# A change to a kernel

A Trainium2 kernel in Tile for eight cores. Each change is traced through the code before it is run; then its result is given, and at the end why.

## The kernel

This version passes the check below. Lines that stand in the diff are not repeated here, as marked.

~~~python
import numpy as np
import concourse.bass as bass
import concourse.tile as tile
from concourse import mybir
F32 = mybir.dt.float32
BF16 = mybir.dt.bfloat16
AF = mybir.ActivationFunctionType
OP = mybir.AluOpType
AX = mybir.AxisListType
H = 16
Q = 56
KV = 1500
NB = 2
ROWS = ("core_a", "core_b", "hbm")
GROUP = [list(range(8))]
def input_shard_spec():
    return {
        "x": (ROWS, None, None),
        "ctx_1024": (ROWS, None, None),
    }
def kernel(tc: tile.TileContext, ins: dict, outs: list) -> None:
    nc = tc.nc
    ins = {k: v[tuple(slice(None) for _ in v.shape)] for k, v in ins.items()}
    out = outs[0][:, :, :]
    pe, act, dve, pool = nc.tensor, nc.scalar, nc.vector, nc.gpsimd
    ident_d = nc.inline_tensor(np.eye(128, dtype=np.float32))
    with (
# ... lines 28 to 35 stand in the diff
            return W.tile(shape, dt, name=name)
        ctxn = wt("ctxn", [128, NB, 12, 130])
        wk = wt("wk", [128, H * 128])
        wv = wt("wv", [128, H * 128])
        wq = wt("wq", [128, 2, H * 128])
# ... lines 41 to 96 stand in the diff
            pool.affine_select(
                out=mask[64 * b : 64 * b + 64, :],
                in_=mask[64 * b : 64 * b + 64, :],
                pattern=[[-1, Q]],
                compare_op=OP.is_ge,
                fill=-3.0e38,
                base=0,
                channel_multiplier=1,
            )
        epsk = wt("epsk", [128, 1], F32)
        dve.memset(epsk[:], 128.0 * 1e-5)
        eps1 = wt("eps1", [128, 1], F32)
        dve.memset(eps1[:], 1e-5)
        g2 = wt("g2", [128, 1], F32)
        dve.tensor_mul(g2[:], gg[:, 0:1], gg[:, 1:2])
        bf = wt("bf", [128, 3, 2], F32)
# ... lines 113 to 130 stand in the diff
                        qk_ps[:, 2 * i + m, :],
                        lhsT=w_[:, c, 8 * m : 8 * m + 8, :],
                        rhs=xT[:, c, :],
                        start=(c == 0),
                        stop=(c == 1),
                    )
        qT = wt("qT", [128, 2, 128])
        kT = wt("kT", [128, 2, 128])
        for m in range(2):
            dve.tensor_scalar(qT[:, m, :], qk_ps[:, m, :], bf[:, 0, m : m + 1], 0.25, op0=OP.add, op1=OP.mult)
            dve.tensor_scalar(kT[:, m, :], qk_ps[:, 2 + m, :], bf[:, 1, m : m + 1], None, op0=OP.add)
        kbd = wt("kbd", [128, 2, NB, 8, Q])
        for m in range(2):
            for b in range(NB):
                pool.tensor_mul(
                    kbd[:, m, b],
                    kT[:, m, 64 * b : 64 * b + Q].unsqueeze(1).to_broadcast([128, 8, Q]),
                    bd8[:].unsqueeze(2).to_broadcast([128, 8, Q]),
# ... lines 149 to 161 stand in the diff
                v_ps[:].rearrange("p (g r d) -> p g r d", g=8, r=2),
                bd2[:].unsqueeze(1).unsqueeze(3).to_broadcast([112, 8, 2, 16]),
            )
# ... lines 165 to 171 stand in the diff
                    lhsT=qT[:, m, 64 * b : 64 * b + 64],
                    rhs=kbd[:, m, b],
                    start=True,
                    stop=True,
                )
            dve.tensor_add(
                s_sb[:, 8 * m : 8 * m + 8, :],
                s_ps[:],
                mask[:].unsqueeze(1).to_broadcast([128, 8, Q]),
# ... lines 181 to 199 stand in the diff
                    y_ps[64 * b : 64 * b + 64, 32 * g : 32 * g + 32],
                    lhsT=pT[:, g, 64 * b : 64 * b + 64],
                    rhs=vbd[b][:, g],
                    start=True,
                    stop=True,
                )
        y = wt("y", [128, H, 16])
# ... lines 207 to 219 stand in the diff
        def layernorm(r, dst, p0, n):
            st = S.tile([128, 6], F32, name="st", tag="st")
            mv = S.tile([128, 2], F32, name="mv", tag="mv")
            rstd = S.tile([128, 1], F32, name="rstd", tag="rstd")
            sl = slice(p0, p0 + n)
            dve.bn_stats(st[sl], r)
            dve.bn_aggr(mv[sl], st[sl])
            lt = S.tile([128, 1], F32, name="lt", tag="lt")
            act.activation(lt[sl], mv[sl, 1:2], AF.Ln, bias=eps1[sl])
            act.activation(rstd[sl], lt[sl], AF.Exp, scale=-0.5)
            dve.tensor_scalar(dst, r, mv[sl, 0:1], rstd[sl], op0=OP.subtract, op1=OP.mult)
        r1 = wt("r1", [128, 256], F32)
        dve.tensor_add(r1[:], o_ps[:], x_in[:])
        x1 = wt("x1", [128, 256], F32)
# ... lines 234 to 240 stand in the diff
        for c in range(2):
            dve.tensor_copy(
                x1T[:, c], x1t_ps[:, c, :].rearrange("p (b q) -> p b q", b=NB)[:, :, 0:Q]
# ... lines 244 to 257 stand in the diff
                    pe.matmul(
                        q_ps[:, i, :],
                        lhsT=wq[:, c, 128 * h : 128 * h + 128],
                        rhs=x1T[:, c],
                        start=(c == 0),
                        stop=(c == 1),
# ... lines 264 to 270 stand in the diff
            qh = S.tile([128, 4, NB * Q], BF16, name="qh", tag="qh")
            dve.scalar_tensor_tensor(
                qh[:].rearrange("p a b -> p (a b)"),
                q_ps[:].rearrange("p a b -> p (a b)"),
                g2[:],
                rq[:],
# ... lines 277 to 283 stand in the diff
                dve.tensor_copy(qp[:, b, 4 * g : 4 * g + 4, :], qp_ps[:, :, b, :])
# ... lines 285 to 460 stand in the diff
            cc.remote_dma_broadcast_einops(every[:], final[:], remote_sem=recv, repeat="R p f -> S p R f")
            cc.wait_inc(recv, 16, acquire=[every[:]])
        o4 = out.rearrange("(r b) i e -> b i r e", b=NB)
        for b in range(NB):
            nc.sync.dma_start(o4[b], every[64 * b : 64 * b + Q])
~~~

## The check

Each version is built for the chip and then run in the instruction-level simulator with its race detector on. The run must end, and the outputs must be finite and agree with the reference within bounds. A version can fail by a data race, a semaphore race, a deadlock, NaN or inf, wrong values, a read of memory that it has not written, or a refusal by the build. The simulator fills memory that was never written with NaN and refuses most reads of bytes that still belong to an earlier tile. Tile gives a tile its slot at its first write; tiles of one tag take their slots in the order in which the code first writes them, while other ready work may be reordered; a deadlock over slots is found when the kernel is built.

## Change 1, to the kernel above

~~~diff
--- before.py
+++ after.py
@@ -28,8 +28,8 @@
         nc.allow_low_precision(reason="0/1 tables"),
         tc.sbuf_pool(name="w", bufs=1) as W,
         tc.sbuf_pool(name="work", bufs=2) as S,
-        tc.psum_pool(name="kp", bufs=2) as KP,
-        tc.psum_pool(name="av", bufs=3) as AV,
+        tc.psum_pool(name="kp", bufs=5) as KP,
+        tc.psum_pool(name="av", bufs=2) as AV,
         tc.psum_pool(name="ss", bufs=1) as SSP,
     ):
         def wt(name, shape, dt=BF16):
@@ -41,56 +41,66 @@
         wo = wt("wo", [128, H, 256])
         p1n = wt("p1n", [128, 8, 256])
         p2n = wt("p2n", [128, 2, 1024])
-        sq_w = wt("sq_w", [128, 2, H, 16])
-        sk_w = wt("sk_w", [128, 2, H, 16])
-        sv_w = wt("sv_w", [128, 2, H, 16])
+        sq_w = wt("sq_w", [128, H, 2, 16])
+        sk_w = wt("sk_w", [128, H, 2, 16])
+        sv_w = wt("sv_w", [128, H, 2, 16])
         so_w = wt("so_w", [128, 2, 256])
         x_in = wt("x_in", [128, 256])
         bqkv = wt("bqkv", [128, 3, 2])
         gg = wt("gg", [128, 2])
         rows = wt("rows", [1, 256 + 1024 + 256])
-        ctx = ins["ctx_1024"]
+        act.preload_act_table_set("natural_log_exp_and_others")
         dve.memset(x_in[:], 0.0)
-        for b in range(NB):
-            nc.sync.dma_start(ctxn[0:125, b, :, 0:128], ctx[b].rearrange("(p t) c -> p t c", t=12))
-            if b == 0:
-                nc.sync.dma_start(wk[:], ins["L0_xattn_Wk"])
-        for b in range(NB):
-            nc.scalar.dma_start(x_in[64 * b : 64 * b + Q, :], ins["x"][b])
-        for w_, nm in ((sq_w, "L0_attn_Wq"), (sk_w, "L0_attn_Wk"), (sv_w, "L0_attn_Wv")):
-            for c in range(2):
-                nc.gpsimd.dma_start(
-                    w_[:, c], ins[nm][:, 128 * c : 128 * c + 128, :].rearrange("h p d -> p h d")
-                )
+        cx = [ins["ctx_1024"][b].rearrange("(p t) c -> p t c", t=12) for b in range(NB)]
+        def ld_ctx(eng, b, k):
+            eng.dma_start(ctxn[0:125, b, 4 * k : 4 * k + 4, 0:128], cx[b][:, 4 * k : 4 * k + 4, :])
+        def ld_row(eng, nm, a, n):
+            eng.dma_start(rows[:, a : a + n], ins[nm].rearrange("(o e) -> o e", o=1))
+        sp = nc.sync
+        ld_ctx(sp, 0, 0)
+        sp.dma_start(wk[:, 0:1024], ins["L0_xattn_Wk"][:, 0:1024])
+        for b in range(NB):
+            act.dma_start(x_in[64 * b : 64 * b + Q, :], ins["x"][b])
+        for w_, nm, eng in (
+            (sq_w, "L0_attn_Wq", act),
+            (sk_w, "L0_attn_Wk", pool),
+            (sv_w, "L0_attn_Wv", pool),
+        ):
+            eng.dma_start(w_[:], ins[nm].rearrange("h (p j) d -> p h j d", j=2))
+        ld_ctx(sp, 0, 1)
+        sp.dma_start(wk[:, 1024:2048], ins["L0_xattn_Wk"][:, 1024:2048])
         for i, nm in enumerate(("L0_attn_bq", "L0_attn_bk", "L0_attn_bv")):
-            nc.gpsimd.dma_start(
+            pool.dma_start(
                 bqkv[:, i, :], ins[nm].rearrange("h d -> (h d)").rearrange("(c p) -> p c", p=128)
             )
-        nc.sync.dma_start(so_w[:], ins["L0_attn_Wo"].rearrange("(c p) e -> p c e", p=128))
-        nc.gpsimd.dma_start(rows[:, 0:256], ins["L0_attn_bo"].rearrange("(o e) -> o e", o=1))
-        nc.gpsimd.dma_start(rows[:, 256:1280], ins["L0_ffn_proj1_bias"].rearrange("(o e) -> o e", o=1))
-        nc.gpsimd.dma_start(rows[:, 1280:1536], ins["L0_ffn_proj2_bias"].rearrange("(o e) -> o e", o=1))
-        nc.gpsimd.dma_start(gg[:, 0:1], ins["L0_xattn_gq"].rearrange("(p o) -> p o", o=1))
-        nc.gpsimd.dma_start(gg[:, 1:2], ins["L0_xattn_gk"].rearrange("(p o) -> p o", o=1))
-        nc.sync.dma_start(wq[:], ins["L0_xattn_Wq"].rearrange("(c p) n -> p c n", p=128))
-        nc.sync.dma_start(wv[:], ins["L0_xattn_Wv"])
-        nc.sync.dma_start(wo[:], ins["L0_xattn_Wo"].rearrange("(h p) e -> p h e", p=128))
-        nc.sync.dma_start(p1n[:], ins["L0_ffn_proj1"].rearrange("(j p) e -> p j e", p=128))
-        nc.sync.dma_start(p2n[:], ins["L0_ffn_proj2"].rearrange("(c p) n -> p c n", p=128))
-        ident_f = wt("ident_f", [128, 128], F32)
+        ld_ctx(sp, 0, 2)
+        sp.dma_start(so_w[:], ins["L0_attn_Wo"].rearrange("(c p) e -> p c e", p=128))
+        sp.dma_start(wq[:], ins["L0_xattn_Wq"].rearrange("(c p) n -> p c n", p=128))
+        ld_row(pool, "L0_attn_bo", 0, 256)
+        pool.dma_start(gg[:, 0:1], ins["L0_xattn_gq"].rearrange("(p o) -> p o", o=1))
+        pool.dma_start(gg[:, 1:2], ins["L0_xattn_gk"].rearrange("(p o) -> p o", o=1))
+        for k in range(3):
+            ld_ctx(sp, 1, k)
+        ld_row(pool, "L0_ffn_proj1_bias", 256, 1024)
+        ld_row(pool, "L0_ffn_proj2_bias", 1280, 256)
+        sp.dma_start(p1n[:], ins["L0_ffn_proj1"].rearrange("(j p) e -> p j e", p=128))
+        sp.dma_start(p2n[:], ins["L0_ffn_proj2"].rearrange("(c p) n -> p c n", p=128))
+        sp.dma_start(wv[:], ins["L0_xattn_Wv"])
+        sp.dma_start(wo[:], ins["L0_xattn_Wo"].rearrange("(h p) e -> p h e", p=128))
+        def band(t, n, width):
+            pool.memset(t, 1.0)
+            for base, cm, st in ((0, 1, -width), (width - 1, -1, width)):
+                pool.affine_select(
+                    out=t, in_=t, pattern=[[st, n]], compare_op=OP.is_ge, fill=0.0, base=base, channel_multiplier=cm
+                )
         ident = wt("ident", [128, 128])
-        nc.sync.dma_start(ident_f[:], ident_d[:, :])
-        dve.tensor_copy(ident[:], ident_f[:])
+        band(ident[:], 128, 1)
         ones = wt("ones", [128, 128])
         dve.memset(ones[:], 1.0)
         bd8 = wt("bd8", [128, 8])
-        dve.tensor_reduce(
-            bd8[:], ident_f[:].rearrange("p (h d) -> p h d", d=16), axis=AX.X, op=OP.add
-        )
+        band(bd8[:], 8, 16)
         bd2 = wt("bd2", [112, 2])
-        dve.tensor_reduce(
-            bd2[:], ident_f[0:112, 0:112].rearrange("p (h d) -> p h d", d=56), axis=AX.X, op=OP.add
-        )
+        band(bd2[:], 2, 56)
         mask = wt("mask", [128, Q], F32)
         pool.memset(mask[:], 0.0)
         for b in range(NB):
@@ -113,18 +123,24 @@
         dve.tensor_copy(bf[:], bqkv[:])
         for b in range(NB):
             pool.memset(ctxn[0:125, b, :, 128:129], 1.0)
+        x2b = wt("x2b", [128, 256])
+        pool.memset(x2b[:], 0.0)
+        x2 = wt("x2", [128, 256], F32)
+        pool.memset(x2[:], 0.0)
         def rsqrt(dst, src, bias, scale=1.0, pre=None):
             tmp = S.tile([dst.shape[0], int(np.prod(dst.shape[1:]))], F32, name="ln_tmp", tag="ln_tmp")
             t = tmp[:]
             act.activation(t, src, AF.Ln, bias=bias, scale=scale)
             act.activation(dst, t, AF.Exp, scale=-0.5)
         xT = wt("xT", [128, 2, 128])
-        tp = AV.tile([128, 2, 128], BF16, name="tp", tag="av")
+        tp = KP.tile([128, 2, 128], BF16, name="tp", tag="kp")
         for c in range(2):
-            pe.transpose(tp[:, c, :], x_in[:, 128 * c : 128 * c + 128], ident[:])
+            pe.transpose(tp[:, c, :], x_in[:].rearrange("t (p j) -> t j p", j=2)[:, c, :], ident[:])
         dve.tensor_copy(xT[:], tp[:])
-        qk_ps = AV.tile([128, 4, 128], F32, name="qk_ps", tag="av")
-        for i, w_ in enumerate((sq_w, sk_w)):
+        qk_ps = KP.tile([128, 4, 128], F32, name="qk_ps", tag="kp")
+        for i, raw in enumerate((sq_w, sk_w)):
+            w_ = wt(f"qkw{i}", [128, 2, H, 16])
+            dve.tensor_copy(w_[:], raw[:].rearrange("p h j d -> p j h d"))
             for m in range(2):
                 for c in range(2):
                     pe.matmul(
@@ -149,13 +165,13 @@
                 )
         vbd = []
         for b in range(NB):
-            v_ps = AV.tile([112, 256], F32, name="v_ps", tag="av")
+            v_ps = KP.tile([112, 256], F32, name="v_ps", tag="kp")
             for c in range(2):
                 xd = S.tile([128, 2, Q], BF16, name="xd", tag="xd", bufs=4)
                 pool.tensor_copy(
                     xd[:], xT[:, c, 64 * b : 64 * b + Q].unsqueeze(1).to_broadcast([128, 2, Q])
                 )
-                pe.matmul(v_ps[:], lhsT=xd[:], rhs=sv_w[:, c], start=(c == 0), stop=(c == 1))
+                pe.matmul(v_ps[:], lhsT=xd[:], rhs=sv_w[:, :, c, :], start=(c == 0), stop=(c == 1))
             vb = wt(f"vbd{b}", [112, 8, 2, 16])
             dve.tensor_mul(
                 vb[:],
@@ -165,7 +181,7 @@
             vbd.append(vb)
         s_sb = wt("s_sb", [128, H, Q], F32)
         for m in range(2):
-            s_ps = AV.tile([128, 8, Q], F32, name="s_ps", tag="av")
+            s_ps = KP.tile([128, 8, Q], F32, name="s_ps", tag="kp")
             for b in range(NB):
                 pe.matmul(
                     s_ps[64 * b : 64 * b + 64],
@@ -181,19 +197,19 @@
             )
         mx = wt("mx", [128, H], F32)
         dve.tensor_reduce(mx[:], s_sb[:], axis=AX.X, op=OP.max)
-        dve.tensor_sub(s_sb[:], s_sb[:], mx[:].unsqueeze(2).to_broadcast([128, H, Q]))
+        pool.tensor_sub(s_sb[:], s_sb[:], mx[:].unsqueeze(2).to_broadcast([128, H, Q]))
         prob = wt("prob", [128, H, Q])
         act.activation(prob[:], s_sb[:], AF.Exp)
         sm = wt("sm", [128, H], F32)
         dve.tensor_reduce(sm[:], prob[:], axis=AX.X, op=OP.add)
         rs = wt("rs", [128, H], F32)
         dve.reciprocal(rs[:], sm[:])
-        pt_ps = AV.tile([112, 8, 128], BF16, name="pt_ps", tag="av")
+        pt_ps = KP.tile([112, 8, 128], BF16, name="pt_ps", tag="kp")
         for g in range(8):
             pe.transpose(pt_ps[:, g, :], prob[:, 2 * g : 2 * g + 2, :], ident[:])
         pT = wt("pTs", [112, 8, 128])
         act.copy(pT[:], pt_ps[:])
-        y_ps = AV.tile([128, 256], F32, name="y_ps", tag="av")
+        y_ps = KP.tile([128, 256], F32, name="y_ps", tag="kp")
         for b in range(NB):
             for g in range(8):
                 pe.matmul(
@@ -207,13 +223,13 @@
         dve.tensor_mul(
             y[:], y_ps[:].rearrange("p (h d) -> p h d", h=H), rs[:].unsqueeze(2).to_broadcast([128, H, 16])
         )
-        yt_ps = AV.tile([128, 2, 128], BF16, name="yt_ps", tag="av")
+        yt_ps = KP.tile([128, 2, 128], BF16, name="yt_ps", tag="kp")
         yT = wt("yT", [128, 2, 128])
         for m in range(2):
             pe.transpose(yt_ps[:, m, :], y[:, 8 * m : 8 * m + 8, :], ident[:])
         for m in range(2):
             dve.tensor_scalar(yT[:, m, :], yt_ps[:, m, :], bf[:, 2, m : m + 1], None, op0=OP.add)
-        o_ps = AV.tile([128, 256], F32, name="o_ps", tag="av")
+        o_ps = KP.tile([128, 256], F32, name="o_ps", tag="kp")
         for m in range(2):
             pe.matmul(o_ps[:], lhsT=yT[:, m, :], rhs=so_w[:, m, :], start=(m == 0), stop=False)
         pe.matmul(o_ps[:], lhsT=ones[0:1, :], rhs=rows[:, 0:256], start=False, stop=True)
@@ -234,7 +250,7 @@
         layernorm(r1[:], x1[:], 0, 128)
         x1b = wt("x1b", [128, 256])
         pool.tensor_copy(x1b[:], x1[:])
-        x1t_ps = AV.tile([128, 2, 128], BF16, name="x1t_ps", tag="av")
+        x1t_ps = KP.tile([128, 2, 128], BF16, name="x1t_ps", tag="kp")
         for c in range(2):
             pe.transpose(x1t_ps[:, c, :], x1b[:, 128 * c : 128 * c + 128], ident[:])
         x1T = wt("x1T", [128, 2, NB, Q])
@@ -244,14 +260,14 @@
             )
         wkT = wt("wkT", [128, H, 128])
         for g in range(2):
-            t_ps = AV.tile([128, 8, 128], BF16, name="t_ps", tag="av")
+            t_ps = KP.tile([128, 8, 128], BF16, name="t_ps", tag="kp")
             for i in range(8):
                 h = 8 * g + i
                 pe.transpose(t_ps[:, i, :], wk[:, 128 * h : 128 * h + 128], ident[:])
             dve.tensor_copy(wkT[:, 8 * g : 8 * g + 8, :], t_ps[:])
         qp = wt("qp", [128, NB, H, Q])
         for g in range(4):
-            q_ps = AV.tile([128, 4, NB * Q], F32, name="q_ps", tag="av")
+            q_ps = KP.tile([128, 4, NB * Q], F32, name="q_ps", tag="kp")
             for i in range(4):
                 h = 4 * g + i
                 for c in range(2):
@@ -264,7 +280,7 @@
                     )
             qs = S.tile([128, 4 * NB * Q], BF16, name="qs", tag="qs")
             act.activation(qs[:], q_ps[:].rearrange("p a b -> p (a b)"), AF.Square)
-            m_ps = AV.tile([128, 4 * NB * Q], F32, name="m_ps", tag="av")
+            m_ps = KP.tile([128, 4 * NB * Q], F32, name="m_ps", tag="kp")
             pe.matmul(m_ps[:], lhsT=ones[:], rhs=qs[:], start=True, stop=True)
             rq = S.tile([128, 4 * NB * Q], F32, name="rq", tag="rq")
             rsqrt(rq[:], m_ps[:], eps1[:], scale=1.0 / 128)
@@ -277,7 +293,7 @@
                 op0=OP.mult,
                 op1=OP.mult,
             )
-            qp_ps = AV.tile([128, 4, NB, Q], F32, name="qp_ps", tag="av")
+            qp_ps = KP.tile([128, 4, NB, Q], F32, name="qp_ps", tag="kp")
             for i in range(4):
                 pe.matmul(qp_ps[:, i], lhsT=wkT[:, 4 * g + i, :], rhs=qh[:, i, :], start=True, stop=True)
             for b in range(NB):
@@ -285,176 +301,225 @@
         ctxT = wt("ctxT", [128, NB, KV + 4])
         for b in range(NB):
             pool.memset(ctxT[:, b, KV : KV + 4], 0.0)
-            for g in range(2):
-                c_ps = KP.tile([128, 6, 128], BF16, name="c_ps", tag="kp")
-                for i in range(6):
-                    pe.transpose(c_ps[:, i, 0:125], ctxn[0:125, b, 6 * g + i, 0:128], ident[0:125, 0:125])
-                dst = ctxT[:, b, 750 * g : 750 * g + 750].rearrange("p (t k) -> p t k", t=6)
-                if g == 0:
-                    dve.tensor_copy(dst, c_ps[:, :, 0:125])
-                else:
-                    act.copy(dst, c_ps[:, :, 0:125])
-        def ffn_weights():
-            p1T = wt("p1T", [128, 2, 1024])
-            p2T = wt("p2T", [128, 8, 256])
-            for c in range(2):
-                t_ps = AV.tile([128, 8, 128], BF16, name="t_ps", tag="av")
-                for j in range(8):
-                    pe.transpose(t_ps[:, j, :], p1n[:, j, 128 * c : 128 * c + 128], ident[:])
-                dve.tensor_copy(p1T[:, c, :], t_ps[:].rearrange("p a b -> p (a b)"))
-                t_ps = AV.tile([128, 8, 128], BF16, name="t_ps", tag="av")
-                for j in range(8):
-                    pe.transpose(t_ps[:, j, :], p2n[:, c, 128 * j : 128 * j + 128], ident[:])
-                dve.tensor_copy(p2T[:, :, 128 * c : 128 * c + 128], t_ps[:])
-            return p1T, p2T
-        p1T, p2T = ffn_weights()
+        def ctx_transpose(b, k):
+            c_ps = KP.tile([128, 4, 128], BF16, name="c_ps", tag="kp")
+            for i in range(4):
+                pe.transpose(c_ps[:, i, 0:125], ctxn[0:125, b, 4 * k + i, 0:128], ident[0:125, 0:125])
+            dst = ctxT[:, b, 500 * k : 500 * k + 500].rearrange("p (t k) -> p t k", t=4)
+            if k == 1:
+                act.copy(dst, c_ps[:, :, 0:125])
+            else:
+                dve.tensor_copy(dst, c_ps[:, :, 0:125])
+        p1T = wt("p1T", [128, 2, 1024])
+        p2T = wt("p2T", [128, 8, 256])
+        def ffn_weights(c):
+            t_ps = KP.tile([128, 8, 128], BF16, name="t_ps", tag="kp")
+            for j in range(8):
+                pe.transpose(t_ps[:, j, :], p1n[:, j, 128 * c : 128 * c + 128], ident[:])
+            act.copy(p1T[:, c, :], t_ps[:].rearrange("p a b -> p (a b)"))
+            t_ps = KP.tile([128, 8, 128], BF16, name="t_ps", tag="kp")
+            for j in range(8):
+                pe.transpose(t_ps[:, j, :], p2n[:, c, 128 * j : 128 * j + 128], ident[:])
+            dve.tensor_copy(p2T[:, :, 128 * c : 128 * c + 128], t_ps[:])
         ss_ps = SSP.tile([128, 6, 4, H], F32, name="ss_ps")
         rk = wt("rk", [128, 6, 4, H], F32)
         final = wt("final", [128, 256])
+        LAG = 6
         def norms(blk):
             b, o = blk // 3, 500 * (blk % 3)
-            for hp in range(8):
-                k_ps = KP.tile([128, 2, 512], F32, name="k_ps", tag="kp")
-                for i in range(2):
-                    h = 2 * hp + i
+            sqs = {}
+            def reduce(h):
+                for t in range(4):
                     pe.matmul(
-                        k_ps[:, i, 0:503],
-                        lhsT=wk[:, 128 * h : 128 * h + 128],
-                        rhs=ctxT[:, b, o : o + 503],
+                        ss_ps[:, blk, t, h : h + 1],
+                        lhsT=sqs[h][:, 125 * t : 125 * t + 128],
+                        rhs=ones[:, 0:1],
                         start=True,
                         stop=True,
                     )
-                sq = S.tile([128, 2, 504], BF16, name="sq", tag="sq", bufs=4)
-                if hp % 8 in (2, 5, 7):
-                    kc = S.tile([128, 2, 504], BF16, name="kc", tag="kc", bufs=3)
-                    dve.tensor_copy(kc[:, :, 0:503], k_ps[:, :, 0:503])
-                    pool.tensor_mul(sq[:, :, 0:503], kc[:, :, 0:503], kc[:, :, 0:503])
+            for h in range(H):
+                k_ps = KP.tile([128, 512], F32, name="k_ps", tag="kp")
+                pe.matmul(
+                    k_ps[:, 0:503],
+                    lhsT=wk[:, 128 * h : 128 * h + 128],
+                    rhs=ctxT[:, b, o : o + 503],
+                    start=True,
+                    stop=True,
+                )
+                sq = S.tile([128, 504], BF16, name="sq", tag="sq", bufs=10)
+                if h % 5 in (1, 3):
+                    kc = S.tile([128, 504], BF16, name="kc", tag="kc", bufs=4)
+                    dve.tensor_copy(kc[:, 0:503], k_ps[:, 0:503])
+                    pool.tensor_mul(sq[:, 0:503], kc[:, 0:503], kc[:, 0:503])
                 else:
-                    act.activation(sq[:, :, 0:503], k_ps[:, :, 0:503], AF.Square)
-                for i in range(2):
-                    for t in range(4):
-                        pe.matmul(
-                            ss_ps[:, blk, t, 2 * hp + i : 2 * hp + i + 1],
-                            lhsT=sq[:, i, 125 * t : 125 * t + 128],
-                            rhs=ones[:, 0:1],
-                            start=True,
-                            stop=True,
-                        )
+                    act.activation(sq[:, 0:503], k_ps[:, 0:503], AF.Square)
+                sqs[h] = sq
+                if h >= LAG:
+                    reduce(h - LAG)
+                yield
+            for h in range(H - LAG, H):
+                reduce(h)
             rsqrt(
                 rk[:, blk].rearrange("p a b -> p (a b)"),
                 ss_ps[:, blk].rearrange("p a b -> p (a b)"),
                 epsk[:],
             )
+            yield
         def attend(blk, av):
             b, o = blk // 3, 500 * (blk % 3)
+            def weighted(tt, pr):
+                for i in range(7):
+                    w_ = pr[0:125, 128 * i : 128 * i + 128]
+                    if i < 6:
+                        parts = [(av[i // 3], 129 * (i % 3), 0, 129)]
+                    else:
+                        parts = [(av[0], 387, 0, 125), (av[1], 387, 125, 129)]
+                    for a_, at, lo, hi in parts:
+                        pe.matmul(
+                            a_[:, at : at + hi - lo],
+                            lhsT=w_,
+                            rhs=ctxn[0:125, b, tt, lo:hi],
+                            start=(tt == 0 and i % 3 == 0 and i < 6),
+                            stop=(tt == 11),
+                            skip_group_check=True,
+                        )
+            last = None
             for t in range(4):
                 tt = 4 * (blk % 3) + t
-                s_ps = KP.tile([128, H, 64], F32, name="st_ps", tag="kp")
+                sc = S.tile([128, H, Q], F32, name="sc", tag="sc", bufs=3)
                 for g in range(2):
+                    s_ps = KP.tile([128, 8, Q], F32, name="st_ps", tag="kp")
                     pe.matmul(
-                        s_ps[:, 8 * g : 8 * g + 8, 0:Q],
+                        s_ps[:],
                         lhsT=ctxT[:, b, o + 125 * t : o + 125 * t + 128],
                         rhs=qp[:, b, 8 * g : 8 * g + 8, :],
                         start=True,
                         stop=True,
                     )
-                sc = S.tile([128, H, Q], F32, name="sc", tag="sc", bufs=3)
-                dve.tensor_mul(
-                    sc[:], s_ps[:, :, 0:Q], rk[:, blk, t, :].unsqueeze(2).to_broadcast([128, H, Q])
-                )
-                pr = S.tile([128, H * Q], BF16, name="pr", tag="pr", bufs=3)
+                    dve.tensor_mul(
+                        sc[:, 8 * g : 8 * g + 8],
+                        s_ps[:],
+                        rk[:, blk, t, 8 * g : 8 * g + 8].unsqueeze(2).to_broadcast([128, 8, Q]),
+                    )
+                pr = S.tile([128, H * Q], BF16, name="pr", tag="pr", bufs=4)
                 act.activation(pr[:], sc[:].rearrange("p a b -> p (a b)"), AF.Exp)
-                for i in range(7):
-                    pe.matmul(
-                        av[i // 3][:, 129 * (i % 3) : 129 * (i % 3) + 129],
-                        lhsT=pr[0:125, 128 * i : 128 * i + 128],
-                        rhs=ctxn[0:125, b, tt, 0:129],
-                        start=(tt == 0 and i % 3 == 0),
-                        stop=(tt == 11),
-                        skip_group_check=True,
-                    )
-        def tail(b, av):
+                if last is not None:
+                    weighted(*last)
+                last = (tt, pr)
+                yield
+            weighted(*last)
+            yield
+        def values(b, av):
             p0 = 64 * b
             rows_ = slice(p0, p0 + Q)
+            an = S.tile([128, 7, 128], BF16, name="an", tag="an")
+            rd = S.tile([128, 7], F32, name="rd", tag="rd", bufs=2)
+            v = [a_[:, 0:387].rearrange("p (n c) -> p n c", c=129) for a_ in av]
+            for k in range(2):
+                dve.reciprocal(rd[:, 3 * k : 3 * k + 3], v[k][:, :, 128])
+            dve.reciprocal(rd[:, 6:7], av[1][:, 390:391])
+            for k in range(2):
+                dve.tensor_mul(
+                    an[:, 3 * k : 3 * k + 3, :],
+                    v[k][:, :, 0:128],
+                    rd[:, 3 * k : 3 * k + 3].unsqueeze(2).to_broadcast([128, 3, 128]),
+                )
+            act.activation(an[:, 6, 0:125], av[0][:, 387:512], AF.Copy, scale=rd[:, 6:7])
+            act.activation(an[:, 6, 125:128], av[1][:, 387:390], AF.Copy, scale=rd[:, 6:7])
             at_ps = KP.tile([128, 7, 128], BF16, name="at_ps", tag="kp")
-            an = S.tile([128, 7, 128], BF16, name="an", tag="an")
-            for k in range(3):
-                n = 3 if k < 2 else 1
-                v = av[k][:, 0 : 129 * n].rearrange("p (n c) -> p n c", c=129)
-                rd = S.tile([128, 3], F32, name="rd", tag="rd", bufs=3)
-                dve.reciprocal(rd[:, 0:n], v[:, :, 128])
-                dve.tensor_mul(
-                    an[:, 3 * k : 3 * k + n, :],
-                    v[:, :, 0:128],
-                    rd[:, 0:n].unsqueeze(2).to_broadcast([128, n, 128]),
-                )
             for i in range(7):
                 pe.transpose(at_ps[:, i, :], an[:, i, :], ident[:])
             aT = S.tile([128, H * Q], BF16, name="aT", tag="aT")
-            act.copy(aT[:], at_ps[:].rearrange("p a b -> p (a b)"))
-            ot_ps = KP.tile([128, H, 64], F32, name="ot_ps", tag="kp")
-            for h in range(H):
-                pe.matmul(
-                    ot_ps[:, h, 0:Q],
-                    lhsT=wv[:, 128 * h : 128 * h + 128],
-                    rhs=aT[:, Q * h : Q * h + Q],
-                    start=True,
-                    stop=True,
-                )
+            af = at_ps[:].rearrange("p a b -> p (a b)")
+            act.copy(aT[:, 0:448], af[:, 0:448])
+            dve.tensor_copy(aT[:, 448:896], af[:, 448:896])
             oT = S.tile([128, H, Q], BF16, name="oT", tag="oT")
-            dve.tensor_copy(oT[:, 0:8], ot_ps[:, 0:8, 0:Q])
-            act.copy(oT[:, 8:16], ot_ps[:, 8:16, 0:Q])
-            xo_ps = AV.tile([128, 256], F32, name="xo_ps", tag="av")
+            for g in range(2):
+                ot_ps = KP.tile([128, 8, Q], F32, name="ot_ps", tag="kp")
+                for i in range(8):
+                    h = 8 * g + i
+                    pe.matmul(
+                        ot_ps[:, i, :],
+                        lhsT=wv[:, 128 * h : 128 * h + 128],
+                        rhs=aT[:, Q * h : Q * h + Q],
+                        start=True,
+                        stop=True,
+                    )
+                if g == 0:
+                    dve.tensor_copy(oT[:, 0:8], ot_ps[:])
+                else:
+                    act.copy(oT[:, 8:16], ot_ps[:])
+            xo_ps = KP.tile([128, 256], F32, name="xo_ps", tag="kp")
             for h in range(H):
                 pe.matmul(xo_ps[rows_], lhsT=oT[:, h, :], rhs=wo[:, h, :], start=(h == 0), stop=(h == 15))
             r2 = S.tile([128, 256], F32, name="r2", tag="r2")
             dve.tensor_add(r2[rows_], xo_ps[rows_], x1[rows_])
-            x2 = S.tile([128, 256], F32, name="x2", tag="x2")
             layernorm(r2[rows_], x2[rows_], p0, Q)
-            x2b = S.tile([128, 256], BF16, name="x2b", tag="x2b")
             dve.tensor_copy(x2b[rows_], x2[rows_])
-            xt_ps = AV.tile([128, 2, 64], BF16, name="xt_ps", tag="av")
+        def ffn():
+            xt_ps = KP.tile([128, 2, 128], BF16, name="xt_ps", tag="kp")
             for c in range(2):
-                pe.transpose(
-                    xt_ps[:, c, 0:Q], x2b[rows_, 128 * c : 128 * c + 128], ident[rows_, p0 : p0 + Q]
-                )
-            x2T = S.tile([128, 2, Q], BF16, name="x2T", tag="x2T")
-            dve.tensor_copy(x2T[:], xt_ps[:, :, 0:Q])
-            h_ps = KP.tile([128, 8, 64], F32, name="h_ps", tag="kp")
+                pe.transpose(xt_ps[:, c, :], x2b[:, 128 * c : 128 * c + 128], ident[:])
+            x2T = wt("x2T", [128, 2, 128])
+            dve.tensor_copy(x2T[:], xt_ps[:])
+            hT = wt("hT", [128, 8, 128])
+            for g in range(2):
+                h_ps = KP.tile([128, 4, 128], F32, name="h_ps", tag="kp")
+                for i in range(4):
+                    j = 4 * g + i
+                    pe.matmul(
+                        h_ps[:, i, :],
+                        lhsT=rows[:, 256 + 128 * j : 256 + 128 * j + 128],
+                        rhs=ones[0:1, :],
+                        start=True,
+                        stop=False,
+                    )
+                    for c in range(2):
+                        pe.matmul(
+                            h_ps[:, i, :],
+                            lhsT=p1T[:, c, 128 * j : 128 * j + 128],
+                            rhs=x2T[:, c, :],
+                            start=False,
+                            stop=(c == 1),
+                        )
+                act.activation(hT[:, 4 * g : 4 * g + 4, :], h_ps[:], AF.Gelu)
+            f_ps = KP.tile([128, 256], F32, name="f_ps", tag="kp")
+            pe.matmul(f_ps[:], lhsT=ones[0:1, :], rhs=rows[:, 1280:1536], start=True, stop=False)
             for j in range(8):
-                for c in range(2):
-                    pe.matmul(
-                        h_ps[:, j, 0:Q],
-                        lhsT=p1T[:, c, 128 * j : 128 * j + 128],
-                        rhs=x2T[:, c, :],
-                        start=(c == 0),
-                        stop=False,
-                    )
-                pe.matmul(
-                    h_ps[:, j, 0:Q],
-                    lhsT=rows[:, 256 + 128 * j : 256 + 128 * j + 128],
-                    rhs=ones[0:1, 0:Q],
-                    start=False,
-                    stop=True,
-                )
-            hT = S.tile([128, 8, Q], BF16, name="hT", tag="hT")
-            act.activation(hT[:], h_ps[:, :, 0:Q], AF.Gelu)
-            f_ps = AV.tile([128, 256], F32, name="f_ps", tag="av")
-            for j in range(8):
-                pe.matmul(f_ps[rows_], lhsT=hT[:, j, :], rhs=p2T[:, j, :], start=(j == 0), stop=False)
-            pe.matmul(f_ps[rows_], lhsT=ones[0:1, 0:Q], rhs=rows[:, 1280:1536], start=False, stop=True)
+                pe.matmul(f_ps[:], lhsT=hT[:, j, :], rhs=p2T[:, j, :], start=False, stop=(j == 7))
             r3 = S.tile([128, 256], F32, name="r3", tag="r3")
-            dve.tensor_add(r3[rows_], f_ps[rows_], x2[rows_])
-            layernorm(r3[rows_], final[rows_], p0, Q)
-        pool.memset(final[:], 0.0)
-        for b in range(NB):
-            av = None
-            for k in range(3):
-                norms(3 * b + k)
-            av = [AV.tile([128, 512], F32, name=f"av{k}", tag="av") for k in range(3)]
-            for k in range(3):
-                attend(3 * b + k, av)
-            tail(b, av)
+            dve.tensor_add(r3[:], f_ps[:], x2[:])
+            layernorm(r3[:], final[:], 0, 128)
+        def run(*gens):
+            for g in gens:
+                for _ in g:
+                    pass
+        def weave(slow, fast):
+            fast = iter(fast)
+            for _ in slow:
+                for _ in range(3):
+                    next(fast, None)
+            for _ in fast:
+                pass
+        for k in range(3):
+            ctx_transpose(0, k)
+            run(norms(k))
+        ctx_transpose(1, 0)
+        run(norms(3))
+        for c in range(2):
+            ffn_weights(c)
+        ctx_transpose(1, 1)
+        ctx_transpose(1, 2)
+        av = [AV.tile([128, 512], F32, name=f"av{k}", tag="av") for k in range(2)]
+        weave(attend(0, av), norms(4))
+        weave(attend(1, av), norms(5))
+        run(attend(2, av))
+        av2 = [AV.tile([128, 512], F32, name=f"av{k}", tag="av") for k in range(2)]
+        values(0, av)
+        for k in range(3):
+            run(attend(3 + k, av2))
+        values(1, av2)
+        ffn()
         every = wt("every", [128, 8, 256])
         with tc.collective(replica_groups=GROUP, shared_outs=[every[:]], sems=1) as cc:
             (recv,) = cc.sems
~~~

### Trace

1. Hunks in order.
 - Pools: `kp` goes from 2 to 5 slots, `av` from 3 to 2, `ss` stays at 1.
 - Loads: `sq_w/sk_w/sv_w` become `[128, H, 2, 16]`, ctx is loaded in thirds, queues change, and a table preload is added.
 - Tables: `band` builds `ident`, `bd8`, `bd2` on GpSimd. `x2b` and `x2` become zeroed `wt` tiles.
 - Self-attention: `xT` channels are interleaved, `qkw0/1` are added, most PSUM tiles move to tag `kp`, and one subtraction moves to `pool`.
 - Context: `ctx_transpose(b, k)` writes 500 columns per call. `ffn_weights(c)` is split.
 - `norms` becomes a generator with `LAG = 6`. `attend` packs seven groups into two banks. `values` and `ffn` replace `tail`, and a new schedule drives them.

2. PSUM slots. The largest `kp` tiles are `k_ps` at 512*4 = 2048 bytes, `qk_ps` at 4*128*4 = 2048, `pt_ps` and `t_ps` at 8*128*2 = 2048, and `h_ps` at 2048. `s_ps`, `ot_ps`, `q_ps` and `at_ps` are 1792. Each fits one bank, so 5 + 2 + 1 = 8 banks, which is what the chip has. `ss_ps` is 6*4*16*4 = 1536 bytes. This fits.

3. Do the interleaved channels agree between x and weights? `"h (p j) d -> p h j d"` puts channel 2p+j at `[p, h, j]`. `x_in[:].rearrange("t (p j) -> t j p", j=2)[:, c, :]` puts channel 2p+c on partition p. The q/k copy `"p h j d -> p j h d"` gives `w_[:, c, 8m:8m+8, :]`, which is 128 columns. For v, `sv_w[:, :, c, :]` is 16*16 = 256 columns, matching `v_ps`. Contraction is over the same channel on both sides, so it closes.

4. Queue change for `sq_w`: `act` now loads it, and a HWDGE queue cannot cast, as the Trainium skill's DMA page says. `x_in`, `wk` and `so_w` are BF16 tiles already filled from `nc.scalar` and `nc.sync`, so those inputs are BF16. The dtype of `L0_attn_Wq` itself is not printed. No contrary line appears.

5. `band`: the first select keeps p - width*j >= 0. The second keeps width-1 - p + width*j >= 0. Together they mean p // width == j. Width 1 with n=128 gives the identity, 16 with 8 gives `bd8`, and 56 with 2 on 112 partitions gives `bd2`. All operands are in SBUF and each core rereads only its own partitions. The values match the old reductions.

6. `pool.tensor_sub(s_sb...)` takes SBUF `s_sb` and `mx`, with no PSUM operand, so it is legal on GpSimd.

7. Packed accumulation in `attend`. At tt=0, i=0 starts `av[0]` and clears the bank's bits, then i=1 and i=2 overwrite columns 129 and 258 onward. i=3 starts `av[1]`. i=6 carries no start: it writes `av[0]` columns 387..511 (125 columns) and `av[1]` columns 387..390 (4 columns). Their bits were cleared by i=0 and i=3, so they overwrite, as the Trainium skill's PSUM page describes. At tt=1 to 11 everything adds. The ones column 128 of i=6 lands at 387+3 = 390, which `dve.reciprocal(rd[:, 6:7], av[1][:, 390:391])` reads. The two `AF.Copy` pieces cover channels 0..124 and 125..127. The arithmetic closes.

8. Slot deadlock? In `norms`, at trip h=6 the live `sq` tiles are 0..6, seven of ten, and `reduce(0)` then frees one. At h=15, tiles 9..15 are live. Only one `norms` runs at a time: `weave` drains `norms(4)` before `norms(5)`. The first `av2` write is in `attend(3)`, after `values(0, av)` has issued every read of `av`. No cycle appears.

9. `weave`: `attend` yields 5 times, so 15 of the 17 `norms` yields are taken inside the loop and the final `for _ in fast` drains the rest. `rk[:, 4]` and `rk[:, 5]` are complete in code order before `attend(4)` and `attend(5)`.

10. Who writes the columns that `norms` reads? The schedule is
 `for k in range(3): ctx_transpose(0, k); run(norms(k))`.
 For k=0, `dst = ctxT[:, b, 500 * k : 500 * k + 500]` writes columns 0..499 of b=0. Then `norms(0)` has o=0 and reads `rhs=ctxT[:, b, o : o + 503]`, columns 0..502. Columns 500, 501 and 502 are written only by `ctx_transpose(0, 1)`, which comes after all of `norms(0)`. The only other writer is `pool.memset(ctxT[:, b, KV : KV + 4], 0.0)`, columns 1500..1503.

11. Could the dependency tracking make the later write come first? In code order the read precedes the write, so the edge is write-after-read: the transpose copy waits for the matmuls. The read therefore sees unwritten bytes on every schedule. For k=1, `norms(1)` reads 500..1002 with 1000..1002 unwritten. For k=2 the read 1000..1502 is covered by the memset. For b=1, `ctx_transpose(1, 0); run(norms(3))` reads 500..502 before `ctx_transpose(1, 1)`. `norms(4)` and `norms(5)` run after all transposes and are clean.

12. How did the old code avoid it? Its loops over b and g wrote both 750-column halves before any `norms` call. The change moves the transposes between the calls while keeping the 503-column window.

13. Does the bad data reach the output? If the read were let through, `k_ps` columns 500..502 would become NaN on all partitions, and so would the same columns of `sq`. In `reduce`, t=3 uses `sqs[h][:, 375:503]`, so the NaN columns become partitions 125..127 of `ss_ps[:, 0, 3, h]`. `rsqrt` would carry them into `rk`, then `sc` and `pr` at partitions 125..127. `weighted` takes `pr[0:125, ...]`, so they stop there. The final values would be finite and correct, but the check also fails a read of memory that was not written, and the first matmul of `norms(0)` makes such a read.

14. Remaining places. In `values`, `xo_ps[rows_]` and the `x2[rows_]` writes match the old ranges, and the padding rows of `x2` and `x2b` come from the memsets. In `ffn`, each `h_ps` column group completes before the next start, so clearing bits loses nothing. `layernorm(r3[:], final[:], 0, 128)` writes all of `final`, replacing the removed memset.

15. Weighing. Packing, slots, layout and tables close. The certain fault is the three-column overrun of `ctxT` in `norms(0)`, again in `norms(1)` and `norms(3)`. It does not depend on the schedule, and no later step undoes it. The forecast is a read of never-written memory, met at the first `k_ps` matmul.

Verdict before the run: it reads memory that it has not written, or goes out of bounds (chance of passing: 10 in 100).

### Result

The version read memory that it had not written, or went out of bounds.

~~~text
concourse.bass_interp.WorkerFailure: Worker process crashed during simulation: 1 (exit code 1), 2 (exit code 1), 3 (exit code 1), 4 (exit code 1), 5 (exit code 1), 6 (exit code 1), 7 (exit code 1), 8 (exit code 1)
Worker 1 raised RuntimeError: Attempt to read data for sbuf tensor ctxT_441 (id: 78) accessed memory that's partially uninitialized
(The other workers' errors are in this exception's `raised`, and on stderr.)
~~~

## Trying a fix

Steps 10 and 11 found it: `ctxT_441` is `ctxT`, whose columns 500..502 `norms(0)` reads too early; `norms(1)` and `norms(3)` repeat the slip. Each needs the following third transposed first. Reordering supplies the true columns; zero filling would give the padding rows of `rk` false norms.

~~~diff
--- before.py
+++ after.py
@@ -502,12 +502,14 @@
             for _ in fast:
                 pass
+        ctx_transpose(0, 0)
         for k in range(3):
-            ctx_transpose(0, k)
+            if k < 2:
+                ctx_transpose(0, k + 1)
             run(norms(k))
         ctx_transpose(1, 0)
+        ctx_transpose(1, 1)
         run(norms(3))
         for c in range(2):
             ffn_weights(c)
-        ctx_transpose(1, 1)
         ctx_transpose(1, 2)
         av = [AV.tile([128, 512], F32, name=f"av{k}", tag="av") for k in range(2)]
~~~

Before `norms(0)`, columns 0..999 are written; before `norms(1)`, 0..1499; `norms(2)` adds the memset columns. For b=1, `norms(3)` has 0..999, and blocks 4 and 5 follow the last transpose. Each `c_ps` is copied out without waiting on later work, so five `kp` slots still suffice and no space is added. The remaining risk is a fault in the packed `av` banks, `values` or `ffn` that the early stop hid. Chance of passing: 85 in 100.

The patched version passed the check.

The run confirms that transposing one third ahead removes the unwritten read and that nothing behind it fails the check; the patched version was not run on a chip. The patch cures the fault. `norms(0)`, `norms(1)` and `norms(3)` now wait for the next third's load and transpose.

## Why change 1 failed

The rule comes from the message: every byte that a plain matmul reads must have been written, whether or not its value is used later. Before the change, the loops that filled both halves of both batches stood ahead of all `norms` calls, so the padded window always fell on written columns.

On a chip (not run) columns 500 to 502 would hold stale bytes. They reach `ss_ps`, `rk` and `pr` only on partitions 125 to 127, and `pr[0:125, ...]` drops those, so by the code the output is unharmed and only the checker objects.

The trace in hindsight. Steps 10 and 11 decided it, and step 12 rightly names the old order. Recounted: 5 + 2 + 1 banks; `sq` 0 to 6 live at the seventh trip and 9 to 15 at the last; 15 of 17 yields in the weave; t=3 spans 375 to 502, so the bad columns land on partitions 125 to 127. Step 4 rested on an unprinted input dtype; the run reached the simulator, and the patched version keeps those loads. It also keeps the two-bank packing, slots and interleaved channels, so steps 2, 3, 7 and 8 stand. Step 13's point that the bad values stop at `pr[0:125, ...]` follows from the code.

To carry over. When a producer loop that ran wholly before its consumer is interleaved with it piece by piece, compare the consumer's read window with what that one piece has written; a window padded past the piece, here 503 against 500, reads its successor's bytes.
